# Interleaving the two recurrence directions in the eigenvalue bisection sweep and the eigenvector recurrence on the Vector engine, with a wait that lags by one instruction

A Trainium2 kernel in raw Bass, reviewed for correctness before it was run.

## The reference

~~~python
import numpy as np
import jax
import jax.numpy as jnp
def _softmax(x, axis=-1):
    return jax.nn.softmax(x, axis=axis)
def _gelu(x):
    return jax.nn.gelu(x, approximate=True)
def _silu(x):
    return jax.nn.silu(x)
def _sigmoid(x):
    return jax.nn.sigmoid(x)
def _layernorm(x, axis=-1, eps=1e-5):
    m = jnp.mean(x, axis=axis, keepdims=True)
    v = jnp.var(x, axis=axis, keepdims=True)
    return (x - m) / jnp.sqrt(v + eps)
def _scatter_add(tgt, idx, src, axis=0):
    return tgt.at[idx].add(src)
def _segment_sum(src, seg, n):
    return jax.ops.segment_sum(src, seg, n)
kernel_name = 'mk_adj_preln_d1_adj_1024_3eb9f1'
def setup_inputs(seed: int = 0):
    np.random.seed(seed)
    _w = jnp.asarray
    def _rec_inputs():
        import jax
        import jax.numpy as jnp
        _gk = jax.random.key(seed)
        x = -7.135e-05 + 1 * jax.random.normal(jax.random.fold_in(_gk, 1), (128, 120, 1024), jnp.float32)
        _w = (1.0 + jnp.arange(120, dtype=jnp.float32)) ** -0.5
        _w = _w / _w.mean()
        _pij = jnp.clip(0.0666667 * _w[:, None] * _w[None, :], 0.0, 1.0)
        _a = jax.random.uniform(jax.random.fold_in(_gk, 2), (120, 120)) < _pij
        _a = jnp.logical_or(_a, jnp.swapaxes(_a, -1, -2))
        _af = _a.astype(jnp.float32)
        _d = jnp.maximum(_af.sum(-1), 1.0) ** -0.5
        _af = _af * _d[..., :, None] * _d[..., None, :]
        adj = _af
        return x, adj
    x, adj = _rec_inputs()
    def _L0_gnn_setup():
        import jax, jax.numpy as jnp
        import numpy as np
        B, N, D_IN, HID, D_OUT = (64, 120, 1024, 128, 1024)
        BN_EPS = 1e-05
        def _pw_conv(x, w, b):
            return jnp.einsum('bcl,oc->bol', x, w) + b[None, :, None]
        def _maxpool2(x):
            Bx, C, L = x.shape
            return x.reshape(Bx, C, L // 2, 2).max(axis=-1)
        key = jax.random.key(seed)
        ks = jax.random.split(key, 12)
        feats = jax.random.normal(ks[0], (B, N, D_IN), jnp.float32)
        R = jax.random.uniform(ks[1], (N, N), jnp.float32)
        A = 0.5 * (R + R.T) * (1.0 - jnp.eye(N, dtype=jnp.float32))
        s = lambda fan: 1.0 / np.sqrt(fan)
        return {'features': feats, 'A': A, 'W1': jax.random.normal(ks[2], (D_IN, HID), jnp.float32) * s(D_IN), 'b1': jnp.zeros((HID,), jnp.float32), 'W2': jax.random.normal(ks[3], (HID, D_OUT), jnp.float32) * s(HID), 'b2': jnp.zeros((D_OUT,), jnp.float32), 'g_w': jax.random.normal(ks[4], (HID, N), jnp.float32) * s(N), 'g_b': jnp.zeros((HID,), jnp.float32), 'th_w': jax.random.normal(ks[5], (HID, N), jnp.float32) * s(N), 'th_b': jnp.zeros((HID,), jnp.float32), 'ph_w': jax.random.normal(ks[6], (HID, N), jnp.float32) * s(N), 'ph_b': jnp.zeros((HID,), jnp.float32), 'wo_w': jax.random.normal(ks[7], (N, HID), jnp.float32) * s(HID), 'wo_b': jnp.zeros((N,), jnp.float32), 'bn_gamma': jax.random.normal(ks[8], (N,), jnp.float32), 'bn_beta': jnp.zeros((N,), jnp.float32), 'bn_mean': jnp.zeros((N,), jnp.float32), 'bn_var': jnp.ones((N,), jnp.float32)}
    _L0_gnn_all = _L0_gnn_setup()
    _L0_gnn_in = {k: v for k, v in _L0_gnn_all.items() if k in ('W1', 'b1', 'W2', 'b2', 'g_w', 'g_b', 'th_w', 'th_b', 'ph_w', 'ph_b', 'wo_w', 'wo_b', 'bn_gamma', 'bn_beta', 'bn_mean', 'bn_var', )}
    del _L0_gnn_all
    return {
        "x": x,
        "adj": adj,
        "L0_gnn_W1": _L0_gnn_in["W1"],
        "L0_gnn_b1": _L0_gnn_in["b1"],
        "L0_gnn_W2": _L0_gnn_in["W2"],
        "L0_gnn_b2": _L0_gnn_in["b2"],
        "L0_gnn_g_w": _L0_gnn_in["g_w"],
        "L0_gnn_g_b": _L0_gnn_in["g_b"],
        "L0_gnn_th_w": _L0_gnn_in["th_w"],
        "L0_gnn_th_b": _L0_gnn_in["th_b"],
        "L0_gnn_ph_w": _L0_gnn_in["ph_w"],
        "L0_gnn_ph_b": _L0_gnn_in["ph_b"],
        "L0_gnn_wo_w": _L0_gnn_in["wo_w"],
        "L0_gnn_wo_b": _L0_gnn_in["wo_b"],
        "L0_gnn_bn_gamma": _L0_gnn_in["bn_gamma"],
        "L0_gnn_bn_beta": _L0_gnn_in["bn_beta"],
        "L0_gnn_bn_mean": _L0_gnn_in["bn_mean"],
        "L0_gnn_bn_var": _L0_gnn_in["bn_var"],
    }
def reference(x, adj, L0_gnn_W1, L0_gnn_b1, L0_gnn_W2, L0_gnn_b2, L0_gnn_g_w, L0_gnn_g_b, L0_gnn_th_w, L0_gnn_th_b, L0_gnn_ph_w, L0_gnn_ph_b, L0_gnn_wo_w, L0_gnn_wo_b, L0_gnn_bn_gamma, L0_gnn_bn_beta, L0_gnn_bn_mean, L0_gnn_bn_var):
    import jax
    import jax.numpy as jnp
    def _L0_gnn_ref(features, A, W1, b1, W2, b2, g_w, g_b, th_w, th_b, ph_w, ph_b, wo_w, wo_b, bn_gamma, bn_beta, bn_mean, bn_var):
        import jax, jax.numpy as jnp
        import numpy as np
        B, N, D_IN, HID, D_OUT = (64, 120, 1024, 128, 1024)
        BN_EPS = 1e-05
        def _pw_conv(x, w, b):
            return jnp.einsum('bcl,oc->bol', x, w) + b[None, :, None]
        def _maxpool2(x):
            Bx, C, L = x.shape
            return x.reshape(Bx, C, L // 2, 2).max(axis=-1)
        degv = A.sum(axis=0) + A.sum(axis=1) - jnp.diagonal(A)
        dinv = jax.lax.stop_gradient(degv ** (-0.5))
        Lap = jnp.diag(degv) - A
        Ln = dinv[:, None] * Lap * dinv[None, :]
        _, U = jnp.linalg.eigh(Ln)
        agg = jnp.einsum('vn,bvd->bnd', U, features)
        h = jax.nn.relu(agg @ W1 + b1)
        out = h @ W2 + b2
        x = out
        g_x = _maxpool2(_pw_conv(x, g_w, g_b)).transpose(0, 2, 1)
        theta_x = _pw_conv(x, th_w, th_b).transpose(0, 2, 1)
        phi_x = _maxpool2(_pw_conv(x, ph_w, ph_b))
        f = jnp.einsum('blc,bcm->blm', theta_x, phi_x)
        f_div_C = jax.nn.softmax(f, axis=-1)
        y = jnp.einsum('blm,bmc->blc', f_div_C, g_x).transpose(0, 2, 1)
        w_y = _pw_conv(y, wo_w, wo_b)
        inv_std = (bn_var + BN_EPS) ** (-0.5)
        w_y = (w_y - bn_mean[None, :, None]) * (inv_std * bn_gamma)[None, :, None] + bn_beta[None, :, None]
        z = w_y + x
        return jnp.einsum('nv,bvd->bnd', U, z) + z
    h = jnp.maximum(_layernorm(x, axis=-1), 0.0)
    x = x + _L0_gnn_ref(h, adj, L0_gnn_W1, L0_gnn_b1, L0_gnn_W2, L0_gnn_b2, L0_gnn_g_w, L0_gnn_g_b, L0_gnn_th_w, L0_gnn_th_b, L0_gnn_ph_w, L0_gnn_ph_b, L0_gnn_wo_w, L0_gnn_wo_b, L0_gnn_bn_gamma, L0_gnn_bn_beta, L0_gnn_bn_mean, L0_gnn_bn_var)
    return x
_drawn_inputs = setup_inputs
def setup_inputs(seed=0):
    import zlib
    import numpy as np
    out = dict(_drawn_inputs(seed))
    spreads = {'L0_gnn_b1': (0.0, 0.1),
     'L0_gnn_b2': (0.0, 0.1),
     'L0_gnn_g_b': (0.0, 0.1),
     'L0_gnn_th_b': (0.0, 0.1),
     'L0_gnn_ph_b': (0.0, 0.1),
     'L0_gnn_wo_b': (0.0, 0.1),
     'L0_gnn_bn_beta': (0.0, 0.1),
     'L0_gnn_bn_mean': (0.0, 0.1),
     'L0_gnn_bn_var': (1.0, 0.2)}
    factors = {}
    for name, (base, spread) in spreads.items():
        noise = np.random.default_rng([zlib.crc32(name.encode()), seed]).standard_normal(out[name].shape)
        drawn = base * np.exp(spread * noise) if base else spread * noise
        out[name] = jnp.asarray(drawn.astype(out[name].dtype))
    for name, factor in factors.items():
        out[name] = (out[name] * factor).astype(out[name].dtype)
    return out
~~~

## The kernel before

This version passed the check below.

Parts that the change does not touch are left out, as marked.

~~~python
from contextlib import ExitStack
import concourse.bass as bass
from concourse import mybir
F32 = mybir.dt.float32
F32R = mybir.dt.float32r
ALU = mybir.AluOpType
ACT = mybir.ActivationFunctionType
AX = mybir.AxisListType
B, N, D, H = 128, 120, 1024, 128
M = D // 2
LN_EPS = 1e-5
BN_EPS = 1e-5
TINY = 1e-30
KC = D // 128
STEPS = N - 2
K = 16
SWEEPS = 6
HALF = N // 2
CUT = 15
OPS = 3 * H + N
CH = D // 128
EIG_TOL = 8.0 * 2.0 ** -24
def build(nc, x, adj, W1, b1, W2, b2, g_w, g_b, th_w, th_b, ph_w, ph_b, wo_w, wo_b,
          bn_gamma, bn_beta, bn_mean, bn_var, out):
    ctx = ExitStack()
    with ctx:
        def sb(name, shape, dt=F32, where=ctx):
            return where.enter_context(nc.sbuf_tensor(name, shape, dt))
        def pb(name, shape, where=ctx):
            return where.enter_context(nc.psum_tensor(name, shape, F32))
        def sem(name):
            return ctx.enter_context(nc.semaphore(name))
        P1 = sb("P1", [128, (B + 1) * H])
        ident = sb("ident", [128, 128])
        Uaug = sb("Uaug", [128, N])
        Cop = sb("Cop", [N, OPS])
        WcT = sb("WcT", [128, N])
        W2hi = sb("W2hi", [128, D], F32R)
        W2lo = sb("W2lo", [128, D], F32R)
        cth = sb("cth", [128, D])
        cres = sb("cres", [N, D])
        cph = sb("cph", [128, D])
        cg = sb("cg", [128, D])
        early = ExitStack()
        with early:
            def eb(name, shape, dt=F32):
                return sb(name, shape, dt, early)
            xin = eb("xin", [N, 2, D])
            frelu = eb("frelu", [N, 2, D])
            junkx = eb("junkx", [N, D])
            fT = eb("fT", [128, 2, KC * N])
            W1s = eb("W1s", [128, KC, H])
            lns = eb("lns", [N, 2, 5])
            rstd = eb("rstd", [N, B])
            lnc = eb("lnc", [N, 3])
            QA = eb("QA", [N, 2 * N])
            strict = eb("strict", [N, N])
            sub = eb("sub", [N, N])
            ones = eb("ones", [N, N])
            sel = eb("sel", [N, 2])
            xcol = eb("xcol", [N, 2])
            u = eb("u", [1, N])
            cu = eb("cu", [1, 2 * N])
            row1 = eb("row1", [1, 3 * N])
            rown = eb("rown", [1, N])
            zw = eb("zw", [1, 3 * N])
            sqj = eb("sqj", [1, 2 * N])
            sc = eb("sc", [1, 12])
            colA = eb("colA", [N, 12])
            LA = eb("LA", [N, 2 * N])
            DE = eb("DE", [N, 2 * N])
            EB = eb("EB", [N, N + 1])
            AE = eb("AE", [N, N + 1])
            E2 = eb("E2", [N, N + 1])
            DP = eb("DP", [N, N, 2])
            E2P = eb("E2P", [N, N, 2])
            RAD = eb("RAD", [N, 2, N])
            kk = eb("kk", [N, K])
            jcol = eb("jcol", [N, 1])
            pv = eb("pv", [N, 16])
            X = eb("X", [N, K])
            SQ = eb("SQ", [N, HALF, 2, K])
            RQ = eb("RQ", [N, 2, K])
            TQ = eb("TQ", [N, 2, K])
            CNT = eb("CNT", [N, K])
            CMP = eb("CMP", [N, K])
            AV = eb("AV", [N, N, 2])
            QV = eb("QV", [N, N, 2])
            RV = eb("RV", [N, 2])
            TV = eb("TV", [N, 2])
            RF = eb("RF", [N, N, 2])
            G = eb("G", [N, N])
            OH = eb("OH", [N, N])
            CM = eb("CM", [N, N + 1])
            FO = eb("FO", [N, N])
            FOr = eb("FOr", [N, N])
            LF = eb("LF", [N, N])
            LB = eb("LB", [N, N])
            ZF = eb("ZF", [N, N])
            ZB = eb("ZB", [N, N])
            Z = eb("Z", [N, N])
            SQZ = eb("SQZ", [N, N])
            CT = eb("CT", [N, 4, 7])
            BK = eb("BK", [N, 16])
            VT = eb("VT", [N, N])
            W2f = eb("W2f", [128, D])
            wn = eb("wn", [128, 3, N])
            wos = eb("wos", [N, H])
            bcol = eb("bcol", [128, 3])
            ccol = eb("ccol", [128, 5])
            ps_rows = pb("ps_rows", [1, 512], early)
            ps_row = ps_rows[:, 0:2 * N]
            ps_up = pb("ps_up", [128, 512], early)
            ps_y = ps_up[0:1, 2 * N:4 * N]
            ps_T = [pb(f"ps_T{i}", [128, 2, 512], early) for i in range(2)]
            ps_m = [pb(f"ps_m{i}", [128, 512], early) for i in range(2)]
        xt = sb("xt", [N, 2, D])
        thf = sb("thf", [128, D])
        h = sb("h", [N, H])
        Thi = sb("Thi", [128, 2, OPS], F32R)
        Tlo = sb("Tlo", [128, 2, OPS], F32R)
        th_hi = sb("th_hi", [128, 2, D], F32R)
        th_lo = sb("th_lo", [128, 2, D], F32R)
        phc = sb("phc", [128, 512])
        gc = sb("gc", [128, 512])
        phf = sb("phf", [128, M])
        ph_hi = sb("ph_hi", [128, 2, M], F32R)
        ph_lo = sb("ph_lo", [128, 2, M], F32R)
        gf = sb("gf", [128, M])
        v_hi = sb("v_hi", [128, 2, 4 * N], F32R)
# ... lines 131 to 146 left out
        pool_step = sem("pool_step")
        dve_step = sem("dve_step")
        dve_out = sem("dve_out")
        pe_out = sem("pe_out")
# ... lines 151 to 207 left out
        SLOTS = B + 5
        @block.sync
        def _(sp):
            sp.dma_start(LA[:, 0:N], adj).then_inc(adj_in, 16)
            n = 0
            for dst, src in (
# ... lines 214 to 221 left out
                (colA[:, 4:5], bn_var.rearrange("(n a) -> n a", a=1)),
                (cth[:, :], b2.rearrange("(a n) -> a n", a=1).to_broadcast([128, D])),
                (cres[:, :], b2.rearrange("(a n) -> a n", a=1).to_broadcast([N, D])),
                (cph[:, :], b2.rearrange("(a n) -> a n", a=1).to_broadcast([128, D])),
                (cg[:, :], b2.rearrange("(a n) -> a n", a=1).to_broadcast([128, D])),
                (bcol[:, 0:1], th_b.rearrange("(n a) -> n a", a=1)),
                (bcol[:, 1:2], ph_b.rearrange("(n a) -> n a", a=1)),
# ... lines 229 to 233 left out
            sp.dma_start(P1[N:N + 1, :].rearrange("a (b j) -> a b j", j=H),
                         b1.rearrange("(a c j) -> a c j", a=1, c=1).to_broadcast([1, B + 1, H])).then_inc(b1_in, 16)
            def load(k, par):
                late(sp, sq_done, k - 1)
# ... lines 238 to 257 left out
        def _(pool):
            n = [0]
            def chain(ins):
                n[0] += 1
                ins.then_inc(pool_step, 1)
                pool.wait_ge(pool_step, n[0])
            for t, v in ((ident, 0.0), (strict, 1.0), (sub, 0.0), (ones, 1.0), (u, 0.0), (cu, 0.0), (zw, 0.0), (row1, 0.0),
# ... lines 265 to 272 left out
            chain(pool.affine_select(out=ident[:, :], in_=ident[:, :], compare_op=ALU.not_equal, fill=1.0,
                                     base=0, pattern=[[-1, 128]], channel_multiplier=1))
            chain(pool.affine_select(out=strict[:, :], in_=strict[:, :], compare_op=ALU.is_gt, fill=0.0,
                                     base=0, pattern=[[-1, N]], channel_multiplier=1))
            chain(pool.affine_select(out=sub[:, :], in_=sub[:, :], compare_op=ALU.not_equal, fill=1.0,
                                     base=-1, pattern=[[-1, N]], channel_multiplier=1))
            chain(pool.iota(kk[:, :], pattern=[[1, K]], base=1, channel_multiplier=0, allow_small_or_imprecise_dtypes=True))
            chain(pool.iota(jcol[:, :], pattern=[[0, 1]], base=0, channel_multiplier=1, allow_small_or_imprecise_dtypes=True))
            pool.memset(X[:, :], 0.0).then_inc(consts, 1)
            pool.wait_ge(dve_out, 1)
# ... lines 283 to 313 left out
            def divide(b, c):
                pool.wait_ge(ri_sb, b * CH + c + 1)
                late(pool, pT_ps, b * CH + c - 3)
                pool.tensor_tensor(pn[:, c % 4, :], p[:, c % 2, :], ri[:, c % 4:c % 4 + 1].to_broadcast([128, M]),
                                   ALU.mult).then_inc(pn_sb, 1)
            def theta_lo(b, par, j):
                f = slice(j * 512, (j + 1) * 512)
                pool.wait_ge(thhi_sb, b * 2 + 1 + j)
                late(pool, S_ps, b * CH - CH)
                pool.tensor_tensor(th_lo[:, par, f], thf[:, f], th_hi[:, par, f].bitcast(F32), ALU.subtract).then_inc(thlo_sb, 1)
            def add_consts(b, par, j):
                f = slice(j * 512, (j + 1) * 512)
# ... lines 326 to 565 left out
                    last = nc.tensor.transpose(ps_P[c % 2][:, m * 128:(m + 1) * 128],
                                               pn[:, c % 4, m * 128:(m + 1) * 128], ident[:, :])
                last.then_inc(pT_ps, 1)
            def attend(b, par, j, m):
                if m == 0:
                    if j == 0:
                        pe.wait_ge(vhi_sb, b + 1)
                        pe.wait_ge(vlo_sb, b + 1)
                    pe.wait_ge(pThi_sb, b * CH + 4 * j + 4)
                    pe.wait_ge(pTlo_sb, b * CH + 4 * j + 4)
                v = slice(m * N, (m + 1) * N)
                last = three(ps_O[j][0:N, :], v_hi[:, par, v], v_lo[:, par, v],
                             pT_hi[:, j, m, :], pT_lo[:, j, m, :], False, m == 3)
                if m == 3:
                    last.then_inc(O_ps, 1)
            def attend_slot(b, par, c, first):
                q = c - LAG
                if q < 0:
                    if not first:
                        attend(b - 1, 1 - par, 0, q + 4)
                elif q < 4:
                    if not first:
                        attend(b - 1, 1 - par, 1, q)
                else:
                    attend(b, par, 0, q - 4)
            def turn(b, par, first=False):
                for c in range(CH):
                    if c >= LAG:
                        turned(b, c - LAG)
                    elif not first:
                        turned(b - 1, c - LAG + CH)
                    scores(b, par, c)
                    attend_slot(b, par, c, first)
                    pieces(head, PE_SLOTS[c], b, par, first)
            for piece in ("h", "T", "th0", "th1", "ph0", "ph1"):
                head(0, 0, piece)
            turn(0, 0, True)
            turn(1, 1)
            rounds(pe, 2, B, turn)
            head(B - 1, 1, "res1")
            for c in range(LAG):
                attend_slot(B, 0, c, False)
                turned(B - 1, c - LAG + CH)
            for m in range(4):
                attend(B - 1, 1, 1, m)
        @block.vector
        def _(dve):
            n = [0]
            base = [0]
            def step(ins):
                n[0] += 1
                ins.then_inc(dve_step, 1)
                dve.wait_ge(dve_step, base[0] + n[0])
            def mark(ins):
                n[0] += 1
                ins.then_inc(dve_step, 1)
            def hand(ins, s=dve_out):
                ins.then_inc(s, 1)
            T = dve.tensor_tensor
            TS = dve.tensor_scalar
            STT = dve.scalar_tensor_tensor
            c_ = lambda t, i: t[:, i:i + 1]
            dve.wait_ge(adj_in, 16)
            dve.wait_ge(consts, 1)
            step(dve.tensor_reduce(c_(pv, 0), LA[:, 0:N], AX.X, ALU.add))
            step(dve.tensor_tensor_reduce(QA[:, 0:N], LA[:, 0:N], ident[0:N, 0:N], 1.0, 0.0, ALU.mult, ALU.add, c_(pv, 1)))
            dve.wait_ge(pe_out, 1)
            step(T(c_(pv, 2), c_(pv, 0), ps_up[0:N, 0:1], ALU.add))
            dve.wait_ge(params, 16 * PARAMS)
            n[0] += 1
            T(c_(colA, 5), c_(pv, 2), c_(pv, 1), ALU.subtract).then_inc(dve_out, 1)
            n[0] -= 1
            dve.wait_ge(dve_out, 1)
            step(STT(out=QA[:, N:2 * N], in0=ident[0:N, 0:N], scalar=c_(colA, 5), in1=LA[:, 0:N],
                     op0=ALU.mult, op1=ALU.subtract))
            dve.wait_ge(pool_out, 1)
            hand(TS(LA[:, N:2 * N], QA[:, N:2 * N], c_(colA, 6), None, ALU.mult))
            dve.wait_ge(pe_out, 2)
            hand(TS(LA[:, 0:N], ps_up[0:N, 0:N], c_(colA, 6), None, ALU.mult))
            dve.wait_ge(pe_out, 3)
            dve.wait_ge(dve_out, 3)
            step(T(QA[:, N:2 * N], ps_up[0:N, 0:N], LA[:, 0:N], ALU.add))
            step(TS(QA[:, N:2 * N], QA[:, N:2 * N], 0.5, None, ALU.mult))
            dve.tensor_copy(QA[:, 0:N], ident[0:N, 0:N]).then_inc(qa_ready, 1)
            T(c_(xcol, 0), QA[:, N:N + 1], strict[:, 0:1], ALU.mult).then_inc(xcol_ready, 1)
            XN, S2, ROOT, GATE, M2, REC, DU, UU, RG, AC = range(10)
            s_ = lambda i: sc[:, i:i + 1]
            def did(ins):
                mark(ins)
                return n[0]
            def need(i):
                dve.wait_ge(dve_step, base[0] + i)
            def row_norm():
                return did(dve.tensor_tensor_reduce(sqj[:, 0:N - 2], u[:, 2:N], u[:, 2:N], 1.0, TINY, ALU.mult,
                                                    ALU.add, s_(XN)))
            def row_rest(i):
                need(i)
                STT(out=s_(S2), in0=u[:, 1:2], scalar=u[:, 1:2], in1=s_(XN), op0=ALU.mult, op1=ALU.add).then_inc(s2_ready, 1)
                mark(TS(s_(GATE), s_(XN), TINY, None, ALU.is_gt))
                mark(TS(s_(M2), u[:, 1:2], 0.0, 2.0, ALU.is_ge, ALU.mult))
            step(dve.tensor_copy(u[:, 1:N], QA[0:1, N + 1:2 * N]))
            row_rest(row_norm())
            lead = n[0]
            def reflect(k, par):
                n[0] = 0
                base[0] = (k * PER) + lead
                dve.wait_ge(root_ready, k + 1)
                need(0)
                i_du = did(STT(out=s_(DU), in0=s_(M2), scalar=-1.0, in1=s_(ROOT), op0=ALU.add, op1=ALU.mult))
                dve.wait_ge(rows_ready, k + 1)
                i_row = did(dve.tensor_copy(row1[:, 0:2 * N], ps_row))
# ... lines 677 to 679 left out
                need(i_row)
                i_z = did(STT(out=zw[:, 0:2 * N], in0=row1[:, 0:2 * N], scalar=s_(DU), in1=ps_y, op0=ALU.mult, op1=ALU.add))
                need(i_u)
                i_uu = did(STT(out=s_(UU), in0=u[:, 1:2], scalar=u[:, 1:2], in1=s_(XN), op0=ALU.mult, op1=ALU.add))
                need(i_z)
                i_dot = did(STT(out=sqj[:, 0:N], in0=u[:, :], scalar=1.0, in1=zw[:, bass.ds(k + N, N)], op0=ALU.mult,
                                op1=ALU.mult, accum_out=s_(AC)))
                need(i_uu)
                i_rec = did(dve.reciprocal(s_(REC), s_(UU)))
                need(i_rec)
                i_rg = did(T(s_(RG), s_(REC), s_(GATE), ALU.mult))
                need(i_rg)
                i_ac = did(TS(s_(AC), s_(AC), s_(RG), -1.0, ALU.mult, ALU.mult))
                i_cu = did(TS(cu[:, bass.ds(k, N)], u[:, :], s_(RG), -2.0, ALU.mult, ALU.mult))
                need(i_ac)
                STT(out=zw[:, bass.ds(k + N, N)], in0=u[:, :], scalar=s_(AC), in1=zw[:, bass.ds(k + N, N)],
                    op0=ALU.mult, op1=ALU.add).then_inc(zw_ready, 1)
                need(i_cu)
                dve.wait_ge(zw_ready, k + 1)
                i_n = did(STT(out=rown[:, 1:N], in0=zw[:, bass.ds(k + N + 2, N - 1)], scalar=cu[:, bass.ds(k + 1, 1)],
                              in1=row1[:, bass.ds(k + N + 2, N - 1)], op0=ALU.mult, op1=ALU.add))
                need(i_n)
                i_x = did(STT(out=u[:, 1:N], in0=cu[:, bass.ds(k + 2, N - 1)], scalar=zw[:, bass.ds(k + N + 1, 1)],
                              in1=rown[:, 1:N], op0=ALU.mult, op1=ALU.add))
                dve.wait_ge(up_ready, k + 1)
                T(QA[:, :], QA[:, :], ps_up[0:N, 0:2 * N], ALU.add).then_inc(qa_ready, 1)
                need(i_x)
                i_s = row_norm()
                dve.wait_ge(qa_ready, k + 2)
                T(xcol[:, 1 - par:2 - par], QA[:, bass.ds(k + N + 1, 1)], strict[:, bass.ds(k + 1, 1)],
                  ALU.mult).then_inc(xcol_ready, 1)
                row_rest(i_s)
                assert n[0] == PER, n[0]
            for k in range(4):
                reflect(k, k % 2)
            rounds(dve, 4, STEPS, reflect)
            base[0] = lead + PER * STEPS
            n[0] = 0
            mark(T(LA[:, 0:N], QA[:, N:2 * N], ident[0:N, 0:N], ALU.mult))
            T(LA[:, N:2 * N], QA[:, N:2 * N], sub[:, :], ALU.mult).then_inc(dve_out, 1)
            dve.wait_ge(pe_out, 4)
            mark(dve.tensor_copy(EB[:, 1:N + 1], ps_up[0:N, N:2 * N]))
            step(dve.tensor_copy(DE[:, 0:N], ps_up[0:N, 0:N]))
            d_ = DE[:, 0:N]
            step(STT(out=AE[:, :], in0=EB[:, :], scalar=-1.0, in1=EB[:, :], op0=ALU.mult, op1=ALU.max))
            mark(T(E2[:, :], EB[:, :], EB[:, :], ALU.mult))
            step(T(RAD[:, 0, :], AE[:, 0:N], AE[:, 1:N + 1], ALU.add))
            mark(TS(E2[:, :], E2[:, :], TINY, None, ALU.max))
            mark(T(RAD[:, 1, :], d_, RAD[:, 0, :], ALU.add))
            step(T(DE[:, N:2 * N], d_, RAD[:, 0, :], ALU.subtract))
            LO, WID, HST, CN, LAM, SS, RN, MN, THR = 0, 1, 2, 3, 4, 5, 6, 7, 8
            mark(dve.tensor_reduce(c_(pv, 9), RAD[:, 1, :], AX.X, ALU.max))
            step(dve.tensor_reduce(c_(pv, LO), DE[:, N:2 * N], AX.X, ALU.min))
            step(T(c_(pv, WID), c_(pv, 9), c_(pv, LO), ALU.subtract))
            step(TS(c_(pv, 10), c_(pv, WID), 1e-5, 1e-6, ALU.mult, ALU.add))
            mark(T(c_(pv, LO), c_(pv, LO), c_(pv, 10), ALU.subtract))
            mark(STT(out=c_(pv, WID), in0=c_(pv, 10), scalar=2.0, in1=c_(pv, WID), op0=ALU.mult, op1=ALU.add))
            mark(dve.tensor_copy(DP[:, :, 0], d_))
            mark(dve.tensor_copy(DP[:, :, 1], d_[:, ::-1]))
            mark(dve.tensor_copy(E2P[:, :, 0], E2[:, 0:N]))
            step(dve.tensor_copy(E2P[:, :, 1], E2[:, N:0:-1]))
            lead2 = base[0] + n[0]
            def sweep(i):
                n[0] = 0
                base[0] = (i * PER2) + lead2
                step(TS(c_(pv, HST), c_(pv, WID), 1.0 / (K + 1), None, ALU.mult))
                step(TS(X[:, :], kk[:, :], c_(pv, HST), c_(pv, LO), ALU.mult, ALU.add))
                pairs = SQ[:, :, :, :].rearrange("p s e k -> p (s e) k")
                step(T(pairs, DP[:, 0:HALF, :].rearrange("p s e -> p (s e)").unsqueeze(2).to_broadcast([N, N, K]),
                       X[:, :].unsqueeze(1).to_broadcast([N, N, K]), ALU.subtract))
                for s in range(1, HALF):
                    step(TS(SQ[:, s - 1, :, :], SQ[:, s - 1, :, :], TINY, None, ALU.add))
                    step(dve.reciprocal(RQ[:, :, :], SQ[:, s - 1, :, :]))
                    step(T(TQ[:, :, :], RQ[:, :, :], E2P[:, s, :].unsqueeze(2).to_broadcast([N, 2, K]), ALU.mult))
                    step(T(SQ[:, s, :, :], SQ[:, s, :, :], TQ[:, :, :], ALU.subtract))
                step(TS(SQ[:, HALF - 1, 0, :], SQ[:, HALF - 1, 0, :], TINY, None, ALU.add))
                step(dve.reciprocal(RQ[:, 0, :], SQ[:, HALF - 1, 0, :]))
                step(TS(TQ[:, 0, :], RQ[:, 0, :], E2[:, HALF:HALF + 1], None, ALU.mult))
                step(T(SQ[:, HALF - 1, 1, :], SQ[:, HALF - 1, 1, :], TQ[:, 0, :], ALU.subtract))
                step(TS(pairs, pairs, 0.0, None, ALU.is_lt))
                step(dve.tensor_reduce(CNT[:, :], pairs.rearrange("p s k -> p k s"), AX.X, ALU.add))
                step(TS(CMP[:, :], CNT[:, :], jcol[:, 0:1], 0.0, ALU.is_le, ALU.add, accum_out=c_(pv, CN)))
                mark(STT(out=c_(pv, LO), in0=c_(pv, CN), scalar=c_(pv, HST), in1=c_(pv, LO), op0=ALU.mult, op1=ALU.add))
                step(dve.tensor_copy(c_(pv, WID), c_(pv, HST)))
                assert n[0] == PER2, n[0]
            with dve.Fori(0, SWEEPS) as i:
                sweep(i)
            base[0] = lead2 + PER2 * SWEEPS
            n[0] = 0
            step(STT(out=c_(pv, LAM), in0=c_(pv, WID), scalar=0.5, in1=c_(pv, LO), op0=ALU.mult, op1=ALU.add))
            step(TS(AV[:, :, :], DP[:, :, :], c_(pv, LAM), None, ALU.subtract))
            step(dve.tensor_copy(QV[:, 0, :], AV[:, 0, :]))
            step(TS(QV[:, 0, :], QV[:, 0, :], TINY, None, ALU.add))
            for s in range(1, N):
                step(dve.reciprocal(RV[:, :], QV[:, s - 1, :]))
                step(T(TV[:, :], RV[:, :], E2P[:, s, :], ALU.mult))
                step(T(QV[:, s, :], AV[:, s, :], TV[:, :], ALU.subtract))
                step(TS(QV[:, s, :], QV[:, s, :], TINY, None, ALU.add))
            mark(dve.reciprocal(RF[:, :, :], QV[:, :, :]))
            step(T(G[:, :], QV[:, :, 0], QV[:, ::-1, 1], ALU.add))
            step(T(G[:, :], G[:, :], AV[:, :, 0], ALU.subtract))
            step(STT(out=OH[:, :], in0=G[:, :], scalar=-1.0, in1=G[:, :], op0=ALU.mult, op1=ALU.max))
            step(dve.tensor_reduce(c_(pv, MN), OH[:, :], AX.X, ALU.min))
            step(TS(G[:, :], OH[:, :], c_(pv, MN), None, ALU.is_le))
            step(dve.tensor_tensor_scan(CM[:, 1:N + 1], G[:, :], G[:, :], 0.0, ALU.max, ALU.max))
            step(T(FO[:, :], CM[:, 1:N + 1], CM[:, 0:N], ALU.subtract))
            mark(dve.tensor_copy(FOr[:, :], FO[:, ::-1]))
            mark(STT(out=LF[:, :], in0=EB[:, N:0:-1], scalar=-1.0, in1=RF[:, ::-1, 0], op0=ALU.mult, op1=ALU.mult))
            step(STT(out=LB[:, :], in0=EB[:, 0:N], scalar=-1.0, in1=RF[:, ::-1, 1], op0=ALU.mult, op1=ALU.mult))
            mark(TS(LF[:, :], LF[:, :], 1e15, -1e15, ALU.min, ALU.max))
            step(TS(LB[:, :], LB[:, :], 1e15, -1e15, ALU.min, ALU.max))
            mark(dve.tensor_tensor_scan(ZF[:, :], LF[:, :], FOr[:, :], 0.0, ALU.mult, ALU.add))
            step(dve.tensor_tensor_scan(ZB[:, :], LB[:, :], FO[:, :], 0.0, ALU.mult, ALU.add))
            step(T(Z[:, :], ZB[:, :], ZF[:, ::-1], ALU.add))
            step(T(Z[:, :], Z[:, :], FO[:, :], ALU.subtract))
            dve.tensor_tensor_reduce(SQZ[:, :], Z[:, :], Z[:, :], 1.0, 0.0, ALU.mult, ALU.add, c_(pv, SS)).then_inc(dve_out, 1)
            TS(c_(colA, 7), c_(colA, 4), BN_EPS, None, ALU.add).then_inc(dve_out, 1)
            mark(dve.tensor_reduce(c_(pv, 9), d_, AX.X, ALU.max))
            step(dve.tensor_reduce(c_(pv, 10), d_, AX.X, ALU.min))
            dve.wait_ge(pool_out, 2)
            step(TS(Z[:, :], Z[:, :], c_(pv, RN), None, ALU.mult))
            ea = AE[:, CUT:N:CUT]
            eb_ = EB[:, CUT:N:CUT]
            mark(STT(out=c_(pv, 10), in0=c_(pv, 10), scalar=-1.0, in1=c_(pv, 9), op0=ALU.mult, op1=ALU.max))
            mark(T(CT[:, 0, :], ea, Z[:, CUT - 1:N - CUT:CUT], ALU.mult))
            mark(T(CT[:, 1, :], eb_, Z[:, CUT:N:CUT], ALU.mult))
            step(T(SQZ[:, :], Z[:, :], Z[:, :], ALU.mult))
            mark(TS(c_(pv, THR), c_(pv, 10), EIG_TOL / 2.0 ** 0.5, None, ALU.mult))
            mark(T(CT[:, 2, :], CT[:, 0, :], CT[:, 1, :], ALU.add))
            step(dve.tensor_reduce(BK[:, 0:8], SQZ[:, :].rearrange("p (b i) -> p b i", i=CUT), AX.X, ALU.add))
            step(T(BK[:, 8:12], BK[:, 0:8:2], BK[:, 1:8:2], ALU.add))
            step(T(BK[:, 12:14], BK[:, 8:12:2], BK[:, 9:12:2], ALU.add))
            ct = lambda i: CT[:, 2, i:i + 1]
            mark(T(c_(pv, 9), c_(BK, 13), c_(BK, 12), ALU.is_ge))
            step(T(c_(pv, 10), c_(BK, 13), c_(BK, 12), ALU.is_lt))
            R1, L1 = c_(pv, 9), c_(pv, 10)
            def pick(dst, tmp, a, b, left, right):
                step(T(tmp, a, left, ALU.mult))
                step(STT(out=dst, in0=b, scalar=right, in1=tmp, op0=ALU.mult, op1=ALU.add))
            t_ = c_(pv, 11)
            pick(CT[:, 3, 0:1], t_, ct(1), ct(5), L1, R1)
            pick(CT[:, 3, 1:2], t_, ct(0), ct(4), L1, R1)
            pick(CT[:, 3, 2:3], t_, ct(2), ct(6), L1, R1)
            pick(c_(BK, 14), t_, c_(BK, 8), c_(BK, 10), L1, R1)
            pick(c_(BK, 15), t_, c_(BK, 9), c_(BK, 11), L1, R1)
            mark(T(c_(pv, 12), c_(BK, 15), c_(BK, 14), ALU.is_ge))
            step(T(c_(pv, 13), c_(BK, 15), c_(BK, 14), ALU.is_lt))
            pick(CT[:, 3, 3:4], t_, CT[:, 3, 1:2], CT[:, 3, 2:3], c_(pv, 13), c_(pv, 12))
            step(STT(out=CT[:, 3, 4:5], in0=CT[:, 3, 0:1], scalar=-1.0, in1=CT[:, 3, 0:1], op0=ALU.mult, op1=ALU.max))
            mark(T(c_(pv, 12), CT[:, 3, 4:5], c_(pv, THR), ALU.is_gt))
            step(T(c_(pv, 13), CT[:, 3, 4:5], c_(pv, THR), ALU.is_le))
            pick(CT[:, 3, 5:6], t_, CT[:, 3, 0:1], CT[:, 3, 3:4], c_(pv, 12), c_(pv, 13))
            step(STT(out=CT[:, 3, 4:5], in0=ct(3), scalar=-1.0, in1=ct(3), op0=ALU.mult, op1=ALU.max))
            mark(T(c_(pv, 12), CT[:, 3, 4:5], c_(pv, THR), ALU.is_gt))
            step(T(c_(pv, 13), CT[:, 3, 4:5], c_(pv, THR), ALU.is_le))
            pick(CT[:, 3, 6:7], t_, ct(3), CT[:, 3, 5:6], c_(pv, 12), c_(pv, 13))
            step(TS(c_(pv, 14), CT[:, 3, 6:7], 0.0, 2.0, ALU.is_lt, ALU.mult))
            step(TS(c_(pv, 14), c_(pv, 14), -1.0, None, ALU.add))
            TS(Z[:, :], Z[:, :], c_(pv, 14), None, ALU.mult).then_inc(dve_out, 1)
            dve.wait_ge(pe_out, 5)
            mark(dve.tensor_copy(Cop[:, 0:3 * H], ps_m[0][0:N, 0:3 * H]))
            dve.wait_ge(pool_out, 3)
            step(T(c_(colA, 8), c_(colA, 8), c_(colA, 1), ALU.mult))
            mark(TS(wos[:, :], wos[:, :], c_(colA, 8), None, ALU.mult))
            step(T(c_(colA, 9), c_(colA, 0), c_(colA, 3), ALU.subtract))
            step(STT(out=c_(colA, 9), in0=c_(colA, 9), scalar=c_(colA, 8), in1=c_(colA, 2), op0=ALU.mult, op1=ALU.add))
            dve.wait_ge(pe_out, 6)
            dve.tensor_copy(VT[:, :], ps_up[0:N, 0:N]).then_inc(dve_out, 1)
# ... lines 848 to 850 left out
            def split(hi, lo, full):
                step(dve.tensor_copy(hi, full))
                mark(T(lo, full, hi.bitcast(F32), ALU.subtract))
            split(W2hi[:, :], W2lo[:, :], W2f[:, :])
            dve.wait_ge(pe_out, 8)
# ... lines 856 to 860 left out
            mark(TS(cres[:, :], cres[:, :], ccol[0:N, 3:4], ccol[0:N, 4:5], ALU.mult, ALU.add))
            dve.wait_ge(dve_step, base[0] + n[0])
            dve.wait_ge(p1_done, B)
            dve.wait_ge(b1_in, 16)
            dve.memset(phf[:, 0:1], 0.0).then_inc(setup_done, 1)
            dve.wait_ge(setup_done, 1)
            def head(b, par, piece):
                if piece == "T":
                    dve.wait_ge(Thi_sb, b + 1)
                    T(Tlo[:, par, :], ps_M[BANK["T"]][:, 0:OPS], Thi[:, par, :].bitcast(F32), ALU.subtract).then_inc(Tlo_sb, 1)
                if piece in ("th0", "th1"):
                    j = int(piece[2])
# ... lines 873 to 887 left out
                if piece == "ph":
                    dve.wait_ge(phhi_sb, b + 1)
                    T(ph_lo[:, par, :], phf[:, :], ph_hi[:, par, :].bitcast(F32), ALU.subtract).then_inc(phlo_sb, 1)
                if piece in ("g0", "g1"):
                    j = int(piece[1])
# ... lines 893 to 895 left out
                if piece in ("gm0", "gm1"):
                    j = int(piece[2])
                    dve.wait_ge(gc_sb, b * 2 + 1 + j)
                    late(dve, v_ps, b)
                    T(gf[:, j * 256:(j + 1) * 256], gc[:, 0::2], gc[:, 1::2], ALU.max).then_inc(gmax_sb, 1)
                if piece in ("fin0", "fin1"):
                    j = int(piece[3])
                    dve.wait_ge(O_ps, b * 2 + j + 1)
                    dve.wait_ge(xc_sb, b * 2 + j + 1)
                    f = slice(j * 512, (j + 1) * 512)
                    T(xt[:, par, f], ps_O[j][0:N, :], xt[:, par, f], ALU.add).then_inc(O_sb, 1)
                if piece == "v":
                    dve.wait_ge(vhi_sb, b + 1)
                    T(v_lo[:, par, :], ps_M[BANK["v"]][:, 0:4 * N], v_hi[:, par, :].bitcast(F32), ALU.subtract).then_inc(vlo_sb, 1)
            def peak(b, c):
                dve.wait_ge(S_ps, b * CH + c + 1)
                late(dve, p_sb, b * CH + c - 3)
                dve.tensor_reduce(nmx[:, c % 4:c % 4 + 1], ps_S[c % 2][:, :], AX.X, ALU.max, negate=True).then_inc(max_sb, 1)
            def recip(b, c):
                dve.wait_ge(p_sb, b * CH + c + 1)
                late(dve, pn_sb, b * CH + c - 3)
                dve.reciprocal(ri[:, c % 4:c % 4 + 1], rs[:, c % 4:c % 4 + 1]).then_inc(ri_sb, 1)
            def turned(b, c):
                half, q = c // 4, c % 4
                dve.wait_ge(pThi_sb, b * CH + c + 1)
                l = slice(q * 128, (q + 1) * 128)
                T(pT_lo[:, half, :, l], ps_P[c % 2][:, :].rearrange("p (m l) -> p m l", l=128),
                  pT_hi[:, half, :, l].bitcast(F32), ALU.subtract).then_inc(pTlo_sb, 1)
            def turn(b, par, first=False):
                for c in range(CH):
                    peak(b, c)
                    if c == 0 and not first:
                        recip(b - 1, CH - 1)
                    elif c > 0:
                        recip(b, c - 1)
                    pieces(head, DVE_EARLY[c], b, par, first)
                    if c >= LAG:
                        turned(b, c - LAG)
                    elif not first:
                        turned(b - 1, c - LAG + CH)
                    pieces(head, DVE_LATE[c], b, par, first)
            for piece in ("T", "th0", "th1", "ph0", "pm0", "ph1", "pm1", "ph"):
                head(0, 0, piece)
            turn(0, 0, True)
            turn(1, 1)
            rounds(dve, 2, B, turn)
            recip(B - 1, CH - 1)
            for c in range(LAG):
                turned(B - 1, c - LAG + CH)
            head(B - 1, 1, "fin0")
            head(B - 1, 1, "fin1")
PARAMS = 18
PER = 15
PER2 = 3 + 4 * (HALF - 1) + 4 + 5
LAG = 3
PE_SLOTS = [[('res1', -1), ('g0', 0), ('h', 1)], [('T', 1), ('g1', 0)], [('th0', 1), ('v', 0)], [('ph0', 1), ('th1', 1)], [('ph1', 1)], [], [('res0', 0)], []]
ACT_SLOTS = [[("h", 1)], [("T", 1)], [("v", 0), ("th0", 1)], [("th1", 1)], [], [("ph", 1)], [], []]
DVE_EARLY = [[], [], [], [], [('fin0', -1)], [], [('ph', 1)], [('fin1', -1)]]
DVE_LATE = [[('g0', 0), ('gm0', 0)], [('T', 1), ('g1', 0), ('gm1', 0)], [('th0', 1), ('v', 0)], [('ph0', 1), ('th1', 1), ('pm0', 1)], [('ph1', 1), ('pm1', 1)], [], [], []]
POOL_CONSTS = (1, 5)
POOL_THETA = (2, 3)
BANK = {"h": 0, "T": 0, "v": 0, "th1": 0, "ph1": 0, "g0": 1, "g1": 1, "th0": 1, "ph0": 1}
_INS = ['x', 'adj'] + ['L0_gnn_' + s for s in (
    'W1', 'b1', 'W2', 'b2', 'g_w', 'g_b', 'th_w', 'th_b', 'ph_w', 'ph_b', 'wo_w', 'wo_b',
    'bn_gamma', 'bn_beta', 'bn_mean', 'bn_var')]
def kernel(**inputs):
    import numpy as _np
    import concourse.bacc as _bacc
    from concourse import mybir as _mybir
    from concourse.bass_utils import run_bass_kernel_spmd as _run
    nc = _bacc.Bacc("TRN2", target_bir_lowering=False, num_devices=1)
    arrays, args = {}, []
    for name in _INS:
        a = _np.ascontiguousarray(inputs[name])
        arrays[f"in_{name}_dram"] = a
        args.append(nc.dram_tensor(f"in_{name}_dram", a.shape, _mybir.dt.from_np(a.dtype), kind="ExternalInput").ap())
    out = nc.dram_tensor("out_dram", (B, N, D), _mybir.dt.float32, kind="ExternalOutput").ap()
    build(nc, *args, out)
    r = _run(nc, [arrays], core_ids=[0])
    return r.results[0]["out_dram"]
~~~

## The change

The Sturm-count sweep and the later pivot recurrence each run two independent chains, one from each end of the tridiagonal matrix. The change issues the two chains alternately and uses a new helper, `other`, which waits only for the instruction before the one just issued, so that one chain's latency hides behind the other's work. A negated table `E2N` lets one `scalar_tensor_tensor` replace a multiply followed by a subtract. `PER2` is updated to the new instruction count.

~~~diff
--- before.py
+++ after.py
@@ -73,8 +73,9 @@
             AE = eb("AE", [N, N + 1])
             E2 = eb("E2", [N, N + 1])
             DP = eb("DP", [N, N, 2])
             E2P = eb("E2P", [N, N, 2])
+            E2N = eb("E2N", [N, N, 2])
             RAD = eb("RAD", [N, 2, N])
             kk = eb("kk", [N, K])
             jcol = eb("jcol", [N, 1])
             pv = eb("pv", [N, 16])
@@ -615,8 +616,12 @@
             def step(ins):
                 n[0] += 1
                 ins.then_inc(dve_step, 1)
                 dve.wait_ge(dve_step, base[0] + n[0])
+            def other(ins):
+                n[0] += 1
+                ins.then_inc(dve_step, 1)
+                dve.wait_ge(dve_step, base[0] + n[0] - 1)
             def mark(ins):
                 n[0] += 1
                 ins.then_inc(dve_step, 1)
             def hand(ins, s=dve_out):
@@ -737,8 +742,9 @@
             mark(dve.tensor_copy(DP[:, :, 0], d_))
             mark(dve.tensor_copy(DP[:, :, 1], d_[:, ::-1]))
             mark(dve.tensor_copy(E2P[:, :, 0], E2[:, 0:N]))
             step(dve.tensor_copy(E2P[:, :, 1], E2[:, N:0:-1]))
+            step(TS(E2N[:, :, :], E2P[:, :, :], -1.0, None, ALU.mult))
             lead2 = base[0] + n[0]
             def sweep(i):
                 n[0] = 0
                 base[0] = (i * PER2) + lead2
@@ -747,16 +753,19 @@
                 pairs = SQ[:, :, :, :].rearrange("p s e k -> p (s e) k")
                 step(T(pairs, DP[:, 0:HALF, :].rearrange("p s e -> p (s e)").unsqueeze(2).to_broadcast([N, N, K]),
                        X[:, :].unsqueeze(1).to_broadcast([N, N, K]), ALU.subtract))
                 for s in range(1, HALF):
-                    step(TS(SQ[:, s - 1, :, :], SQ[:, s - 1, :, :], TINY, None, ALU.add))
-                    step(dve.reciprocal(RQ[:, :, :], SQ[:, s - 1, :, :]))
-                    step(T(TQ[:, :, :], RQ[:, :, :], E2P[:, s, :].unsqueeze(2).to_broadcast([N, 2, K]), ALU.mult))
-                    step(T(SQ[:, s, :, :], SQ[:, s, :, :], TQ[:, :, :], ALU.subtract))
-                step(TS(SQ[:, HALF - 1, 0, :], SQ[:, HALF - 1, 0, :], TINY, None, ALU.add))
+                    for e in range(2):
+                        other(TS(SQ[:, s - 1, e, :], SQ[:, s - 1, e, :], TINY, None, ALU.add))
+                    for e in range(2):
+                        other(dve.reciprocal(RQ[:, e, :], SQ[:, s - 1, e, :]))
+                    for e in range(2):
+                        other(STT(out=SQ[:, s, e, :], in0=RQ[:, e, :], scalar=E2N[:, s, e:e + 1], in1=SQ[:, s, e, :],
+                                  op0=ALU.mult, op1=ALU.add))
+                other(TS(SQ[:, HALF - 1, 0, :], SQ[:, HALF - 1, 0, :], TINY, None, ALU.add))
                 step(dve.reciprocal(RQ[:, 0, :], SQ[:, HALF - 1, 0, :]))
-                step(TS(TQ[:, 0, :], RQ[:, 0, :], E2[:, HALF:HALF + 1], None, ALU.mult))
-                step(T(SQ[:, HALF - 1, 1, :], SQ[:, HALF - 1, 1, :], TQ[:, 0, :], ALU.subtract))
+                step(STT(out=SQ[:, HALF - 1, 1, :], in0=RQ[:, 0, :], scalar=E2N[:, HALF, 0:1], in1=SQ[:, HALF - 1, 1, :],
+                         op0=ALU.mult, op1=ALU.add))
                 step(TS(pairs, pairs, 0.0, None, ALU.is_lt))
                 step(dve.tensor_reduce(CNT[:, :], pairs.rearrange("p s k -> p k s"), AX.X, ALU.add))
                 step(TS(CMP[:, :], CNT[:, :], jcol[:, 0:1], 0.0, ALU.is_le, ALU.add, accum_out=c_(pv, CN)))
                 mark(STT(out=c_(pv, LO), in0=c_(pv, CN), scalar=c_(pv, HST), in1=c_(pv, LO), op0=ALU.mult, op1=ALU.add))
@@ -770,12 +779,16 @@
             step(TS(AV[:, :, :], DP[:, :, :], c_(pv, LAM), None, ALU.subtract))
             step(dve.tensor_copy(QV[:, 0, :], AV[:, 0, :]))
             step(TS(QV[:, 0, :], QV[:, 0, :], TINY, None, ALU.add))
             for s in range(1, N):
-                step(dve.reciprocal(RV[:, :], QV[:, s - 1, :]))
-                step(T(TV[:, :], RV[:, :], E2P[:, s, :], ALU.mult))
-                step(T(QV[:, s, :], AV[:, s, :], TV[:, :], ALU.subtract))
-                step(TS(QV[:, s, :], QV[:, s, :], TINY, None, ALU.add))
+                for e in range(2):
+                    other(dve.reciprocal(RV[:, e:e + 1], QV[:, s - 1, e:e + 1]))
+                for e in range(2):
+                    other(STT(out=QV[:, s, e:e + 1], in0=RV[:, e:e + 1], scalar=E2N[:, s, e:e + 1], in1=AV[:, s, e:e + 1],
+                              op0=ALU.mult, op1=ALU.add))
+                for e in range(2):
+                    other(TS(QV[:, s, e:e + 1], QV[:, s, e:e + 1], TINY, None, ALU.add))
+            dve.wait_ge(dve_step, base[0] + n[0])
             mark(dve.reciprocal(RF[:, :, :], QV[:, :, :]))
             step(T(G[:, :], QV[:, :, 0], QV[:, ::-1, 1], ALU.add))
             step(T(G[:, :], G[:, :], AV[:, :, 0], ALU.subtract))
             step(STT(out=OH[:, :], in0=G[:, :], scalar=-1.0, in1=G[:, :], op0=ALU.mult, op1=ALU.max))
@@ -945,9 +958,9 @@
             head(B - 1, 1, "fin0")
             head(B - 1, 1, "fin1")
 PARAMS = 18
 PER = 15
-PER2 = 3 + 4 * (HALF - 1) + 4 + 5
+PER2 = 3 + 6 * (HALF - 1) + 3 + 5
 LAG = 3
 PE_SLOTS = [[('res1', -1), ('g0', 0), ('h', 1)], [('T', 1), ('g1', 0)], [('th0', 1), ('v', 0)], [('ph0', 1), ('th1', 1)], [('ph1', 1)], [], [('res0', 0)], []]
 ACT_SLOTS = [[("h", 1)], [("T", 1)], [("v", 0), ("th0", 1)], [("th1", 1)], [], [("ph", 1)], [], []]
 DVE_EARLY = [[], [], [], [], [('fin0', -1)], [], [('ph', 1)], [('fin1', -1)]]
~~~

## The check

The check is the build for the chip, then a run in the instruction-level simulator with its race detector on. The run must end, and the outputs must be finite and agree with the reference within bounds. The ways it can end:

A. it passes
B. a data race: two accesses to the same memory (SBUF, PSUM or DRAM) that nothing orders, a PSUM bank conflict among them
C. a semaphore race: a wait that different increments can meet, or an increment or clear that is not ordered with a wait and can change what the wait sees
D. deadlock or hang: instructions wait on each other for ever, whether the build finds the cycle, the simulator stops, or the run times out
E. NaN or inf turns up in an output or on the way
F. wrong values: finite, but they differ from the reference by more than the check allows
G. a read of memory that was never written or still holds another tile's data, or an access out of bounds
H. the build refuses the kernel: no space, an operand or instruction that the hardware rules do not allow, or a check of the builder such as low-precision accumulation
I. the chip stops the program with an error

## The review, before the run

**The new wait.** `other` increments `n[0]`, attaches the increment, then waits for `base[0] + n[0] - 1`. When instruction i+1 issues, everything up to i-1 has finished and i may still be in flight. This is safe only if no instruction depends on its immediate predecessor. Waiting on a partial count with a later increment outstanding has a precedent in the passing kernel: in `reflect`, `need(i_z)` runs after `i_uu` has been issued.

**Sweep, trips s = 1..59.** Call the six instructions A0 A1 (add TINY), R0 R1 (reciprocal), S0 S1 (update).
- R0 reads what A0 wrote. The wait after A1 covers A0.
- R1 needs A1, S0 needs R0 and S1 needs R1. Each is two back and covered.
- The next trip's A0 needs S0, covered by the wait after S1. A1 needs S1, covered by the wait after A0.
- Rewriting `RQ[:, e, :]` comes after its previous reader has finished.

The loop is safe.

**Sweep tail: least trust.** After s = 59 only one chain remains:
`other(TS(SQ[:, HALF - 1, 0, :], ...TINY...))`
`step(dve.reciprocal(RQ[:, 0, :], SQ[:, HALF - 1, 0, :]))`

Within a trip of `sweep`, counts 1–3 are the setup and 4–357 are the loop (6·59 = 354). The TS is 358 and the reciprocal is 359. The wait after the TS is for `base + 357`, which is S1 of s = 59. Nothing waits for 358 before the reciprocal reads the 16 values per partition that the TS is writing.

There is no second-chain instruction between the two to supply the missing distance. The old code used `step` here, which waited for the TS itself. The `step` on the reciprocal waits only after it has been issued, so it does not help.

The Trainium skill's VectorE page says that the pipeline drain does not make a same-engine read-after-write safe and that a semaphore is needed. The passing kernel agrees in practice: the adjacent Vector dependencies it shows are closed with `step`, `need` or an explicit wait. A race detector should report this write/read pair on `SQ`, in the first of the six sweeps. The simulated values might still be right, since TINY is 1e-30, but the accesses are unordered.

**The rest of the tail.** The final STT reads `RQ[:, 0, :]` after a full `step`, and S1's output was covered at 357. `pairs` is read after another `step`.

**Pivot recurrence.** Reciprocal, STT and TINY add run in pairs, so every dependency is two back. The next reciprocal on `QV[:, s - 1, 0]` needs the TINY add for e = 0, covered by the wait after e = 1. After the loop, `dve.wait_ge(dve_step, base[0] + n[0])` drains the last add before `RF` is computed. That is the drain the sweep tail lacks.

**Counts.** 3 + 354 + 3 + 5 = 365 equals `PER2 = 3 + 6 * (HALF - 1) + 3 + 5`, so the assert holds. `lead2` is taken after the step that writes `E2N`. The later `base[0] = lead2 + PER2 * SWEEPS` follows.

**Indices and layout.** `E2N[:, HALF, 0:1]` equals minus `E2[:, HALF]`, the old operand. The scalars are `[N, 1]`, and all operands are fp32 starting at partition 0. `E2N` is fully written before any read.

**Space.** `E2N` adds 960 bytes per partition. The visible persistent and early tensors come to roughly 165 KiB, below the usable 208 KiB. Later early tensors shift, but the handover to the main phase still goes through `setup_done`.

**Numerics.** `RQ * (-E2) + SQ` matches the former subtraction, and the TINY guards stay.

Chances: A 7%, B 86%, C 2%, D 1%, E 1%, F 1%, G 1%, H 1%, I 0%.

Forecast: B

## The result

The version failed with a data race.

~~~text
RaceCondition: Single-core race (core 0)
READ(SQ) without proper synchronization with prior op WRITE(SQ) which is DVE instruction #2757, but this READ is only synchronized with DVE instructions through #2756.
Prior Instruction I-4313 : DVE TensorScalarPtr wait:S[dve_step]>=R[DVE_tmp_4310] out=[dt.float32@SQ_set+1888:[[1920, 120], [1, 16]]] in=[dt.float32@SQ_set+1888:[[1920, 120], [1, 16]], 0.000000000000000000000000000001] op0=AluOpType.add reverse0=False op1=AluOpType.bypass reverse1=False apply_transpose=False is_tensor_scalar_addr=False is_scalar_tensor_tensor=False is_tensor_tensor_scan=False negate_second_output=False  update:S[dve_step]++1
Current Instruction I-4317 : DVE Reciprocal wait:S[dve_step]>=R[DVE_tmp_4314] out=[dt.float32@RQ_set:[[32, 120], [1, 16]]] in=[dt.float32@SQ_set+1888:[[1920, 120], [1, 16]]]  update:S[dve_step]++1
~~~

## The repair

A later version passed the same check. Against the failing version:

~~~diff
--- before.py
+++ after.py
@@ -755,19 +755,19 @@
                        X[:, :].unsqueeze(1).to_broadcast([N, N, K]), ALU.subtract))
                 for s in range(1, HALF):
                     for e in range(2):
                         other(TS(SQ[:, s - 1, e, :], SQ[:, s - 1, e, :], TINY, None, ALU.add))
                     for e in range(2):
                         other(dve.reciprocal(RQ[:, e, :], SQ[:, s - 1, e, :]))
                     for e in range(2):
                         other(STT(out=SQ[:, s, e, :], in0=RQ[:, e, :], scalar=E2N[:, s, e:e + 1], in1=SQ[:, s, e, :],
                                   op0=ALU.mult, op1=ALU.add))
-                other(TS(SQ[:, HALF - 1, 0, :], SQ[:, HALF - 1, 0, :], TINY, None, ALU.add))
+                step(TS(SQ[:, HALF - 1, 0, :], SQ[:, HALF - 1, 0, :], TINY, None, ALU.add))
                 step(dve.reciprocal(RQ[:, 0, :], SQ[:, HALF - 1, 0, :]))
                 step(STT(out=SQ[:, HALF - 1, 1, :], in0=RQ[:, 0, :], scalar=E2N[:, HALF, 0:1], in1=SQ[:, HALF - 1, 1, :],
                          op0=ALU.mult, op1=ALU.add))
                 step(TS(pairs, pairs, 0.0, None, ALU.is_lt))
                 step(dve.tensor_reduce(CNT[:, :], pairs.rearrange("p s k -> p k s"), AX.X, ALU.add))
                 step(TS(CMP[:, :], CNT[:, :], jcol[:, 0:1], 0.0, ALU.is_le, ALU.add, accum_out=c_(pv, CN)))
                 mark(STT(out=c_(pv, LO), in0=c_(pv, CN), scalar=c_(pv, HST), in1=c_(pv, LO), op0=ALU.mult, op1=ALU.add))
                 step(dve.tensor_copy(c_(pv, WID), c_(pv, HST)))
                 assert n[0] == PER2, n[0]
~~~

## Why

The fault is the first line after the interleaved loop in `sweep`:

`other(TS(SQ[:, HALF - 1, 0, :], SQ[:, HALF - 1, 0, :], TINY, None, ALU.add))`

The line below it is `step(dve.reciprocal(RQ[:, 0, :], SQ[:, HALF - 1, 0, :]))`, which reads exactly what the add writes.

`other` counts the instruction it has just issued, then waits for `base[0] + n[0] - 1`, one less. The newest instruction may therefore still be in flight when the next one starts. That suits a loop where consecutive instructions belong to different chains, so that each dependency reaches two instructions back. After the loop one chain is left: the add and the reciprocal are neighbours on the same 16 columns, so the dependency reaches one back.

Counted within one sweep:
- 1 to 3 are the setup steps.
- 4 to 357 are the loop, 59 trips of six.
- 358 is the add and 359 is the reciprocal.

The wait between 358 and 359 asks for `base[0] + 357`, which leaves out the add. The `step` on the reciprocal waits for 359, but only after the reciprocal has been issued.

The message says the same. The prior write is DVE instruction #2757, and the read is synchronized only through #2756. Both access patterns start at `SQ_set+1888`. A row of `SQ` is 60 × 2 × 16 = 1920 elements, and 59 × 32 = 1888, so the address is `SQ[:, 59, 0, :]`. The prior op adds the constant 1e-30, and the current op is a Reciprocal into `RQ` at offset 0, which is `RQ[:, 0, :]`.

The repair changes one word: `other` becomes `step` on that add. The wait then asks for `base[0] + 358`, so the reciprocal cannot start before the add has completed. This is a cure, since the missing ordering is now there. Both helpers add one to `n[0]`, so the total stays at 365 and `assert n[0] == PER2, n[0]` still holds.

The rest of the change has nothing to do with the fault. The repaired version keeps the following and passed the same check:
- the `other` calls inside the 59-trip loop
- the pivot recurrence with its closing `dve.wait_ge(dve_step, base[0] + n[0])`
- `E2N` and the fused `scalar_tensor_tensor` lines
- the new `PER2`

The report does not say which of the six sweeps it stopped in. Every sweep contains the same pair. Whether the failing version would have given right values in the simulator is not shown, because the run ended at the race.

## On a chip

It can do harm: the Trainium skill's VectorE page reports measured stale reads between two consecutive Vector instructions with no semaphore wait between them. From the code, a stale read here would fetch pivots without the added 1e-30, which changes an ordinary pivot not at all in fp32 but leaves a zero or near-zero pivot unguarded before the reciprocal. This case on a chip: not run.

## The review in hindsight

The forecast and the place were right. The deciding step was to number the instructions across the end of the loop: "The TS is 358 and the reciprocal is 359. The wait after the TS is for `base + 357`". It then observed that no second-chain instruction stands between them. That matches the tool's #2757 against #2756.

The review also cleared the loop body and the pivot recurrence by a distance-two test, and `PER2` by a count, and the passing repair bears this out, as it leaves all of them alone.

One detail the message does not state outright. The review placed the report "in the first of the six sweeps". The message names no trip. The pair is present in every sweep and the sweeps run in order, so the first is where a detector would be expected to meet it.

## What to carry to other kernels

A wait that lags by one instruction does not order an instruction after its immediate predecessor, so check that none reads or overwrites what that predecessor writes, or overwrites what it reads. When chains are interleaved this way, count the dependency distance at the end of the loop, where one chain may run on alone and the distance may fall to one. Put a full wait between the two neighbours, as the repair does after the tail's add and as the pivot recurrence does after its last add. A full wait placed between the loop and the tail's add would not have covered that add. Issue order on the Vector engine is no substitute for a semaphore wait between a write and the read that follows it.
